# A change to a kernel

A Trainium2 kernel in raw Bass. Each change is traced through the code before it is run; then its result is given, and at the end why.

## The inputs

The reference program's inputs, by name, type and shape:

~~~text
x: float32 [1, 128, 256]
ctx_1024: float32 [1, 12544, 256]
mask_BxS2_ff1: float32 [1, 12544]
mask_BxSxS2_bk0: bool [1, 128, 12544]
L0_xattn_gamma_x: float32 [256]
L0_xattn_beta_x: float32 [256]
L0_xattn_gamma_l: float32 [256]
L0_xattn_beta_l: float32 [256]
L0_xattn_Wq: float32 [256, 512]
L0_xattn_Wkv: float32 [256, 1024]
L0_xattn_Wo: float32 [512, 256]
L0_attn_W_in: float32 [1024, 256]
L0_attn_conv_w: float32 [512, 1, 4]
L0_attn_conv_b: float32 [512]
L0_attn_A_log: float32 [512, 16]
L0_attn_D: float32 [512]
L0_attn_W_out: float32 [256, 512]
L0_ffn_shared_w1: float32 [256, 1024]
L0_ffn_shared_b1: float32 [1024]
L0_ffn_shared_w2: float32 [1024, 256]
L0_ffn_shared_b2: float32 [256]
L0_ffn_router_w: float32 [256, 8]
L0_ffn_router_b: float32 [8]
L0_ffn_exp_w1: float32 [8, 256, 1024]
L0_ffn_exp_b1: float32 [8, 1024]
L0_ffn_exp_w2: float32 [8, 1024, 256]
L0_ffn_exp_b2: float32 [8, 256]
L1_xattn_wq: float32 [256, 256]
L1_xattn_bq: float32 [256]
L1_xattn_wk: float32 [256, 256]
L1_xattn_bk: float32 [256]
L1_xattn_wv: float32 [256, 256]
L1_xattn_bv: float32 [256]
L1_attn_time_mix_k: float32 [1, 1, 256]
L1_attn_time_mix_v: float32 [1, 1, 256]
L1_attn_time_mix_r: float32 [1, 1, 256]
L1_attn_time_mix_g: float32 [1, 1, 256]
L1_attn_time_decay: float32 [16]
L1_attn_time_faaaa: float32 [16]
L1_attn_W_r: float32 [256, 256]
L1_attn_W_k: float32 [256, 256]
L1_attn_W_v: float32 [256, 256]
L1_attn_W_g: float32 [256, 256]
L1_attn_W_o: float32 [256, 256]
L1_attn_ln_w: float32 [256]
L1_attn_ln_b: float32 [256]
L1_ffn_W1: float32 [8, 256, 1024]
L1_ffn_b1: float32 [8, 1024]
L1_ffn_W2: float32 [8, 1024, 256]
L1_ffn_b2: float32 [8, 256]
L1_ffn_Wr: float32 [256, 8]
L1_ffn_br: float32 [8]
L2_xattn_ln_g: float32 [256]
L2_xattn_ln_b: float32 [256]
L2_xattn_w_in: float32 [1024, 256]
L2_xattn_wp_w1: float32 [128, 256]
L2_xattn_wp_b1: float32 [128]
L2_xattn_wp_ln_g: float32 [128]
L2_xattn_wp_ln_b: float32 [128]
L2_xattn_wp_w2: float32 [3, 128]
L2_xattn_wp_b2: float32 [3]
L2_xattn_w_out: float32 [256, 1024]
L2_xattn_b_out: float32 [256]
L2_attn_W_in: float32 [256, 1024]
L2_attn_W_conv: float32 [512, 1, 4]
L2_attn_b_conv: float32 [512]
L2_attn_W_xproj: float32 [512, 48]
L2_attn_W_dt: float32 [16, 512]
L2_attn_b_dt: float32 [512]
L2_attn_A_log: float32 [512, 16]
L2_attn_D: float32 [512]
L2_attn_W_out: float32 [512, 256]
L2_ffn_w1: float32 [256, 128]
L2_ffn_b1: float32 [128]
L2_ffn_w2: float32 [128, 8]
L2_ffn_b2: float32 [8]
L2_ffn_expert_W: float32 [8, 256, 256]
L2_ffn_expert_b: float32 [8, 256]
L3_attn_Wq: float32 [256, 256]
L3_attn_bq: float32 [256]
L3_attn_Wk: float32 [256, 256]
L3_attn_bk: float32 [256]
L3_attn_Wv: float32 [256, 256]
L3_attn_bv: float32 [256]
L3_ffn_W1: float32 [8, 256, 1024]
L3_ffn_b1: float32 [8, 1024]
L3_ffn_W2: float32 [8, 1024, 256]
L3_ffn_b2: float32 [8, 256]
~~~

## The kernel

This version passes the check below. Parts that the changes do not touch are left out, as marked.

~~~python
from contextlib import ExitStack
import numpy as np
import concourse.bass as bass
from concourse import mybir
P = 128
DIM = 256
DC = DIM // P
BANK = 512
EPS = 1e-5
ALU = mybir.AluOpType
ACT = mybir.ActivationFunctionType
AX = mybir.AxisListType
# ... lines 13 to 16 left out
TILES = 7
CHUNK = TILES * P
# ... lines 19 to 29 left out
class Stage:
# ... lines 31 to 37 left out
    def sb(self, name, shape, dt=F32):
        return self.memory.enter_context(self.nc.sbuf_tensor(f"{self.name}_{name}", shape, dt))
    def psum(self, name, banks=1):
        shape = [P, BANK] if banks == 1 else [P, banks, BANK]
        return self.memory.enter_context(self.nc.psum_tensor(f"{self.name}_{name}", shape, F32))
    def sem(self, name):
        if name not in self.sems:
            self.sems[name] = self.memory.enter_context(self.nc.semaphore(f"{self.name}_{name}"))
        return self.sems[name]
    def counted(self, name):
        if name not in self.sems:
            self.unstarted.append(self.sem(name))
        return self.sems[name]
    def __exit__(self, *e):
        if e[0] is None:
            engines = (self.nc.sync, self.nc.gpsimd, self.nc.scalar, self.nc.vector)
            ending = [self] + self.outer
            for n, numbers in enumerate(runs_of(s.num for stage in ending for s in stage.sems.values())):
# ... lines 56 to 66 left out
    S.unstarted = []
def after(eng, sem, n):
    eng.wait_ge(sem, n + 1)
class Link:
    def __init__(self, eng, sem):
        self.eng, self.sem, self.n = eng, sem, 0
# ... lines 73 to 78 left out
        self.sem, self.total = sem, 0
# ... lines 80 to 82 left out
def run_ahead(eng, steps, first, both, second, started=False):
# ... lines 84 to 90 left out
def norm_vector(dve, link, S, tag, x, xn, w, rows=P):
# ... lines 92 to 99 left out
def norm_scalar(act, S, tag, w, rows=P):
    act.wait_ge(S.sem(tag + "_var"), 1)
    act.activation(w[:rows, 9:10], w[:rows, 8:9], ACT.Sqrt).then_inc(S.sem(tag + "_std"), 1)
def turn_tensor(pe, S, tag, xn, ps, ident, ready=None):
    pe.wait_ge(S.sem(ready or tag + "_xn"), 1)
    for c in range(DC):
        last = pe.transpose(ps[:, c * P:(c + 1) * P], xn[:, c * P:(c + 1) * P], ident[:, :])
# ... lines 107 to 132 left out
class ExpertWeights:
    def __init__(self, nc, name, pairs, depth=4, small=()):
        self.S, self.pairs, self.depth = Stage(nc, name + "w"), pairs, depth
# ... lines 136 to 140 left out
    def load(self, sp, e):
        S, k = self.S, e % self.depth
        first, second = self.pairs[e]
        if e >= self.depth:
            sp.wait_ge(S.sem("h"), e - self.depth + 1)
        sp.dma_start(self.w1[k][:, :, :], by_rows(first)).then_inc(S.sem(f"w1_{k}"), 16)
# ... lines 147 to 164 left out
    def hidden(self, pe, e, bank, x, banks=2):
        S, k, last = self.S, e % self.depth, None
# ... lines 167 to 175 left out
        S, last = self.S, None
# ... lines 177 to 182 left out
    def output(self, pe, e, hT, out, whole=True):
        S, k, last = self.S, e % self.depth, None
# ... lines 185 to 188 left out
        for f in range(8):
            last = pe.matmul(out, hT[:, f, :], self.w2[k][:, f, :], start=(whole and f == 0), stop=(whole and f == 7),
                             skip_group_check=not whole)
# ... lines 192 to 194 left out
        self.S = Stage(nc, name)
# ... lines 196 to 210 left out
def l3_attn(nc, A, R):
    H, HD = 16, 16
    R.experts = ExpertWeights(nc, "l3f", [(A["L3_ffn_W1"][e], A["L3_ffn_W2"][e]) for e in range(8)], small=[
        ("b1r", [64, P], [(slice(0, 64), A["L3_ffn_b1"].rearrange("e (f p) -> (e f) p", p=P))]),
        ("b2", [8, DIM], [(slice(0, 8), A["L3_ffn_b2"])])])
# ... lines 216 to 264 left out
def l3_ffn(nc, A, R):
    E, FF = 8, 1024
    FC = FF // P
    LIM = 24
    X = R.experts
    with Stage(nc, "l3f") as S:
        S.ends_with(X.S, R.ahead.S)
        b1 = S.sb("b1", [P, E, FC])
# ... lines 273 to 282 left out
        py = [S.psum(f"py{b}") for b in range(2)]
        with S.nc.Block() as block:
# ... lines 285 to 288 left out
            def _(dve):
# ... lines 290 to 293 left out
                dve.tensor_copy(b1[:, :, :], pm[:, 0:E * FC].rearrange("p (e f) -> p e f", e=E)).then_inc(
# ... lines 295 to 350 left out
class KeyStats:
    DEPTH = 4
# ... lines 353 to 355 left out
    def __init__(self, nc, S, A, R, mem, rows):
        def sb(name, shape, dt=F32):
            return mem.enter_context(nc.sbuf_tensor(f"{S.name}_stats_{name}", shape, dt))
        self.total, self.minus = [sb(n, [P, R.keys // P]) for n in ("total", "minus")]
        self.junk = [sb(f"junk{t}", [P, DIM]) for t in range(self.BY_SCALAR)]
        self.S, self.R, self.M = S, R, R.keys // CHUNK
# ... lines 362 to 369 left out
        self.bank = mem.enter_context(nc.psum_tensor(f"{S.name}_stats_bank", [P, BANK], F32))
    def sem(self, n):
        return self.S.sem("stats_" + n)
# ... lines 373 to 387 left out
    def squares_about_mean(self, act, m):
        b, first = m % self.DEPTH, m * TILES
# ... lines 390 to 398 left out
        act.activation(self.minus[:, both], self.total[:, both], ACT.Copy, scale=-1.0 / DIM).then_inc(self.sem("minus"), 1)
# ... lines 400 to 406 left out
        at = self.pieces[k]
        last = at.stop // TILES
        dve.wait_ge(self.sem("read"), last)
        for first, stop in self.parts[k]:
# ... lines 411 to 422 left out
        at = self.pieces[k]
# ... lines 424 to 426 left out
        at = self.pieces[k]
        dve.wait_ge(self.sem("root"), k + 1)
        dve.reciprocal(self.R.rs[:, at], self.gap[:, at]).then_inc(self.sem("columns"), 1)
    def turn(self, pe, k):
        at = self.pieces[k]
        pe.wait_ge(self.sem("columns"), k + 1)
        pe.transpose(self.bank[0:at.stop - at.start, k * P:(k + 1) * P], self.R.rs[:, at], self.R.ident[:, :]).then_inc(
            self.sem("turned"), 1)
    def copy(self, dve, k):
        n = self.pieces[k].stop - self.pieces[k].start
        dve.wait_ge(self.sem("turned"), k + 1)
        dve.tensor_copy(self.rows[k][0:n, :], self.bank[0:n, k * P:(k + 1) * P]).then_inc(self.sem("copied"), 1)
    def store(self, sp, k):
        at = self.pieces[k]
# ... lines 441 to 443 left out
class KeyPassLoads:
    def __init__(self, nc, S, A, R):
        self.S = S
# ... lines 447 to 453 left out
    def sem(self, n):
        return self.S.counted("max_" + n)
    def keys(self, sp, b, i):
        sp.dma_start(self.raw[b][:, :, :], self.raw_src[bass.ds(2 * i + b, 1)].squeeze(0)).then_inc(self.sem(f"raw{b}"), 16)
    def factors(self, sp, b, i):
        sp.dma_start(self.rs[b][:, :], self.rs_src[bass.ds(2 * i + b, 1)].broadcast_to([P, MAX_CHUNK])).then_inc(
# ... lines 460 to 464 left out
def rotated_keys(nc, S, A, R, qb, w_k, bias_k, other, top, chunks, seed, loads):
# ... lines 466 to 472 left out
    with ExitStack() as mem:
        def sb(name, shape, dt=F32):
            return mem.enter_context(nc.sbuf_tensor(f"{S.name}_max_{name}", shape, dt))
        def ps(name, banks=1):
            shape = [P, BANK] if banks == 1 else [P, banks, BANK]
            return mem.enter_context(nc.psum_tensor(f"{S.name}_max_{name}", shape, F32))
# ... lines 479 to 488 left out
        sem = lambda n: S.counted("max_" + n)
        number = lambda b, i: 2 * i + b
        with nc.Block() as block:
# ... lines 492 to 531 left out
            def _(dve):
                dve.wait_ge(S.sem("max_started"), 3)
                def scale(b, i):
                    after(dve, sem(f"raw{b}"), (i + 1) * 32)
                    dve.tensor_tensor(xin[b][:, :, :], raw[b][:, :, :],
                                      rs[b][:, :].unsqueeze(1).broadcast_to([P, DC, MAX_CHUNK]), ALU.mult).then_inc(
# ... lines 538 to 595 left out
            def _(act):
# ... lines 597 to 602 left out
                def round_keys(b, i, p):
# ... lines 604 to 606 left out
                    act.activation(kb[b][:, p::2, :], kf[b][:, p::2, :], ACT.Copy).then_inc(
                        sem(f"kb{b}"), 1)
                def copy_scores(b, i, p):
                    after(act, sem(f"scored{b}"), 2 * i + p + 1)
                    after(act, sem(f"folded{p}"), number(b, i) + 1 + p)
                    for h in range(0, HEADS, 2):
                        act.activation(near[p][:, h:h + 2, :], psc[:, h:h + 2, 0:MAX_CHUNK], ACT.Copy).then_inc(
# ... lines 614 to 699 left out
STACK = 16 * len(PARTS_OF_K)
# ... lines 701 to 722 left out
        self.S, self.rows, self.qT, self.copies = S, rows, qT, copies
# ... lines 724 to 748 left out
class KeyChunks:
    def __init__(self, nc, S, A, R, mem, heads, kc, kt_src, v_src, project, masks):
        def sb(name, shape, dt=F32):
            return mem.enter_context(nc.sbuf_tensor(f"{S.name}_att_{name}", shape, dt))
        self.S, self.masks, self.wide = S, masks, heads == 8
# ... lines 754 to 767 left out
        sem = lambda n: self.S.counted("att_" + n)
# ... lines 769 to 776 left out
def attend(nc, S, R, heads, per_chunk, q, chunks, w_v, bias_v, top, masks, O, sums, last_tile=None, side=None):
# ... lines 778 to 785 left out
    with mem:
        def sb(name, shape, dt=F32):
            return mem.enter_context(nc.sbuf_tensor(f"{S.name}_att_{name}", shape, dt))
# ... lines 789 to 807 left out
        sem = lambda n: S.counted("att_" + n)
# ... lines 809 to 826 left out
        with nc.Block() as block:
# ... lines 828 to 853 left out
            def _(dve):
                if wide:
                    dve.tensor_copy(top_wide[:, :, :], top[:, :].unsqueeze(2).broadcast_to([P, heads, P])).then_inc(
# ... lines 857 to 948 left out
            def _(pe):
# ... lines 950 to 1034 left out
                for i in range(steps):
                    for t in range(0, per_body, 2):
                        if t + 2 < per_body:
                            begin(i, t + 2)
                        elif i + 1 < steps:
# ... lines 1040 to 1045 left out
            @block.gpsimd
            def _(pool):
                start_counts(pool, S)
                pool.sem_inc(S.sem("counts_started"), 1)
SPLIT = CHUNK // 2
PAIRS = 2 * TILES
# ... lines 1052 to 1057 stand in the diff
    def __init__(self, nc, S, A, R, mem, src=None, halves=False, spare=None):
        def sb(name, shape, dt=F32):
            return mem.enter_context(nc.sbuf_tensor(f"{S.name}_side_{name}", shape, dt))
        self.S, self.per_chunk = S, 2 if halves else 1
        if spare is None:
            self.xin, self.rest = sb("xin", [P, DC, CHUNK]), sb("rest", [P, DC, CHUNK])
# ... lines 1064 to 1071 left out
    def sem(self, n):
        return self.S.counted("side_" + n)
# ... lines 1074 to 1085 left out
    def high(self, act, i, b, c):
# ... lines 1087 to 1093 left out
        act.activation(self.parts(b)[:, 0, c, :], self.kf[:, c, :], ACT.Copy).then_inc(self.sem("high"), 1)
    def middle(self, act, i, b):
        after(act, self.sem("rest"), 2 * i + b + 1)
        act.activation(self.parts(b)[:, 1], self.rest[:, :, :], ACT.Copy).then_inc(self.sem("middle"), 1)
    def middle_half(self, act, i, b, c):
        after(act, self.sem("rest"), 2 * (2 * i + b) + c + 1)
        act.activation(self.parts(b)[:, 1, c, :], self.rest[:, c, :], ACT.Copy).then_inc(self.sem("middle"), 1)
# ... lines 1101 to 1130 left out
        self.vin, self.mrow = sb("first_vin", [P, DC * CHUNK]), sb("first_mrow", [P, CHUNK])
# ... lines 1132 to 1136 left out
class Heads16:
    def __init__(self, nc, S, A, R, masks):
        self.nc, self.S, self.A, self.R, self.keyed = nc, S, A, R, masks == "key"
        first = R.first
        self.high, self.kt = [first.high], [first.kt]
        if self.keyed:
            self.vin = [first.vin[:, :].rearrange("p (c k) -> p c k", c=DC)]
            self.mrow = [first.mrow]
            self.mask_src = R.mask_bias.rearrange("o (n k) -> n o k", k=CHUNK)
        else:
            self.vin = [first.vin[:, :].rearrange("p (t d) -> p t d", t=TILES)]
# ... lines 1148 to 1150 left out
        self.v_src = A["ctxT"].rearrange("(c p) (n k) -> n p c k", p=P, k=CHUNK) if self.keyed else A["ctx"].rearrange(
            "(n t p) d -> n p t d", t=TILES, p=P)
    def allocate(self, mem, q_rows, proj):
        nc, S = self.nc, self.S
        def sb(name, shape, dt=F32):
            return mem.enter_context(nc.sbuf_tensor(f"{S.name}_{name}", shape, dt))
        self.q_rows, self.proj = q_rows, proj
        self.high.append(sb("high1", [P, DC, CHUNK], BF16))
        self.vin.append(sb("vin1", [P, DC, CHUNK] if self.keyed else [P, TILES, DIM]))
        self.kt.append(sb("kt1", [STACK + 3, 16, CHUNK], BF16))
        if self.keyed:
            self.mrow.append(sb("mrow1", [P, CHUNK]))
# ... lines 1163 to 1169 stand in the diff
        return self.S.counted("fl_" + n)
    def load_high(self, sp, i, b):
        src, sem = self.high_src[bass.ds(i * 2 + b, 1)].squeeze(0), self.sem(f"high{b}")
        sp.dma_start(self.high[b][:, :, 0:SPLIT], src[:, :, 0:SPLIT]).then_inc(sem, 16)
        sp.dma_start(self.high[b][64:P, :, SPLIT:], src[0:64, :, SPLIT:]).then_inc(sem, 16)
# ... lines 1175 to 1178 left out
    def load_mask(self, sp, i, b):
        src = self.mask_src[bass.ds(i * 2 + b, 1)].squeeze(0)
        if self.keyed:
            sp.dma_start(self.mrow[b][:, :], src.broadcast_to([P, CHUNK])).then_inc(self.sem(f"mrow{b}"), 16)
# ... lines 1183 to 1187 left out
    def ones_rows(self, sp, b):
        sp.dma_start(self.kt[b][STACK:STACK + 3, :, :], self.R.ones_row.unsqueeze(0).broadcast_to(
# ... lines 1190 to 1197 left out
    def run(self, lead, q, qb, qb_turned, O, bias):
        nc, S, R, keyed, sem, q_rows = self.nc, self.S, self.R, self.keyed, self.sem, self.q_rows
# ... lines 1200 to 1203 left out
        high, vin, kt, mrow = self.high, self.vin, self.kt, self.mrow
# ... lines 1205 to 1207 left out
        def exists(i, b, n):
            return not isinstance(i, int) or 2 * i + b + n < C
# ... lines 1210 to 1220 left out
        def ring_items(more):
            items = []
            for j in range(PAIRS):
                items += [("quad", 2 * j), ("quad", 2 * j + 1)]
                if keyed and j % 2 == 0 and j // 2 + 1 < TILES:
# ... lines 1226 to 1231 stand in the diff
                    items.append(("factors", 0))
# ... lines 1233 to 1239 stand in the diff
            return (full if exists(i, b, 1) else short).index(item)
        def unit_list(i, b, t, late):
            slot = (t, late)
            found = [(*ahead(i, b, 1), AHEAD_UNITS + n) for n, at in enumerate(LATE_TILES) if at == slot and exists(i, b, 1)]
            return found + [(*ahead(i, b, 2), n) for n, at in enumerate(EARLY_TILES) if at == slot and exists(i, b, 2)]
        with mem:
            def sb(name, shape, dt=F32):
                return mem.enter_context(nc.sbuf_tensor(f"{S.name}_{name}", shape, dt))
# ... lines 1248 to 1254 left out
            ring, pm = self.ring, self.pm
            rows_dram = nc.dram_tensor(f"{S.name}_top_rows", (3, H, P), BF16, kind="Internal").ap()
            o_sb = F[:, :].rearrange("p (s q) -> p s q", s=4)
            rec, out = sb("rec", [P, H]), sb("out", [P, H, 16])
            top_at = DIM if keyed else 0
            if keyed:
                w_v = self.proj
            with nc.Block() as block:
                @block.sync
                def _(sp):
# ... lines 1265 to 1279 left out
                    def body(i, b):
                        m = 2 * i + b
                        i1, b1 = ahead(i, b, 1)
                        i2, b2 = ahead(i, b, 2)
                        if exists(i, b, 2):
# ... lines 1285 to 1288 left out
                        if exists(i, b, 1):
                            if keyed:
                                after(sp, filled, N * m + full.index(("values", TILES - 1)) + 1)
                            else:
                                after(sp, sem(f"v{b1}"), i1)
                            sp.sem_inc(S.sem("values_begun"), 1)
                            self.load_values(sp, i1, b1)
                            after(sp, weighed, PAIRS * m + begun)
                            sp.sem_inc(S.sem("stack_begun"), 1)
                            self.load_stack(sp, i1, b1)
                            top_to_rows(i1, b1)
                    bodies(sp, body)
                @block.vector
                def _(dve):
                    lead.vector(dve)
                    dve.wait_ge(S.sem("constants"), 7)
                    def mask_bias(i, b):
# ... lines 1306 to 1314 stand in the diff
                            after(dve, sem(f"mrow{b}"), (i + 1) * 16 if keyed else i + 1)
                            after(dve, sem("max_read"), units * m)
                            if not isinstance(m, int) or m > 1:
                                after(dve, sem("gap"), m - 1)
                        after(dve, sem(f"maxima{x % 2}"), units // 2 * m + x // 2 + 1)
                        dve.sem_inc(S.sem("max_begun"), 1)
                        dve.tensor_tensor_reduce(junk[x % 2][:, :, :], pm[x % 2][:, :, 0:SPLIT],
                                                 mrow[b][:, :].rearrange("p (s k) -> p s k", s=2), 1.0,
                                                 top[1 - b][:, x:x + 1], ALU.add, ALU.max,
                                                 top[b][:, x:x + 1]).then_inc(sem("max_read"), 1)
                    def split_top(i, b, count):
                        m = 2 * i + b
                        k = 0
                        def link(ins):
                            nonlocal k
                            k += 1
                            ins.then_inc(sem("split_link"), 1)
                            after(dve, sem("split_link"), m * 5 + k)
                        after(dve, sem("rows_out"), m * 16)
                        after(dve, taken, count)
                        for n in range(3):
                            link(dve.tensor_copy(parts[:, n, :], topT[:, :]))
                            if n < 2:
                                link(dve.tensor_tensor(topT[:, :], topT[:, :], parts[:, n, :], ALU.subtract))
                        dve.sem_inc(sem("split"), 1)
                    if not keyed:
# ... lines 1341 to 1349 stand in the diff
                    dve.wait_ge(S.sem("zeroed"), 1)
                    def body(i, b):
                        m = 2 * i + b
                        i1, b1 = ahead(i, b, 1)
# ... lines 1354 to 1361 stand in the diff
                                dve.tensor_tensor(gap[:, :], top[b][:, :], top[b1][:, :], ALU.subtract).then_inc(
                                    sem("gap"), 1)
                            if t == GAP_TILE and not keyed and exists(i, b, 2):
                                mask_bias(*ahead(i, b, 2))
                            for unit in unit_list(i, b, t, 0) + unit_list(i, b, t, 1):
                                maximum(*unit)
                            if t == SPLIT_TILE and exists(i, b, 1):
                                at = full.index(("values", TOP_PAIR // 2 + 1) if keyed else ("top", 0))
                                split_top(i1, b1, N * (m + 1) + at + 1)
# ... lines 1371 to 1379 left out
                    rows = ring[0][:, :].rearrange("p (h f) -> p h f", f=32)
                    link(dve.reciprocal(rec[:, :], rows[:, :, 16]))
                    link(dve.tensor_tensor(out[:, :, :], rows[:, :, 0:16],
                                           rec[:, :].unsqueeze(2).broadcast_to([P, H, 16]), ALU.mult))
                    dve.tensor_tensor(R.x[:, :], R.x[:, :], out[:, :, :].rearrange("p h d -> p (h d)"), ALU.add)
                @block.scalar
                def _(act):
                    lead.scalar(act)
                    q.queue(act)
                    act.sem_inc(taken, N - first + 1)
                    def quad(i, b, n, at):
# ... lines 1391 to 1393 left out
                        after(act, filled, N * (m + 1) + at + 1)
                        into, scores = pt[(TILES * 4 * b + n) % PROBS][:, :, :], ring[at % 3][:, :].rearrange("p (k q) -> p k q", q=P)
                        if keyed:
# ... lines 1397 to 1400 left out
                            ins = act.activation(into, scores, ACT.Exp)
                        ins.then_inc(taken, 1)
                    def values(b, t, bank):
                        return act.activation(v[b][:, t, :, 0:16], bank[:, 0:DIM].rearrange("p (h d) -> p h d", h=H),
                                              ACT.Copy)
# ... lines 1406 to 1413 stand in the diff
                    def body(i, b):
                        m = 2 * i + b
                        i1, b1 = ahead(i, b, 1)
# ... lines 1417 to 1422 stand in the diff
                                               ACT.Exp).then_inc(sem("fac"), 1)
                            if kind != "quad":
                                after(act, filled, N * (m + 1) + at + 1)
                            if kind == "values":
                                copied = values(b if n else b1, n, ring[at % 3])
                            has_top = exists(i, b, 1) and (kind == "top" or (kind == "values" and n == TOP_PAIR // 2 + 1))
                            if has_top:
                                after(act, sem("split"), m + 1)
# ... lines 1431 to 1436 stand in the diff
                    act.activation(fac[:, 0, 0:1], R.ident[:, 0:1], ACT.Exp)
                    bodies(act, body)
                @block.tensor
                def _(pe):
                    lead.tensor(pe)
                    pe.sem_inc(filled, N - first + 1)
# ... lines 1443 to 1445 left out
                    def value_unit(i, b, t, bank):
                        if t == 0:
                            after(pe, sem(f"vin{b}"), (i + 1) * 16)
                        for d in range(DC):
                            last = pe.matmul(bank[:, 0:DIM], vin[b][:, d, t * P:(t + 1) * P], w_v[:, d, :],
                                             start=(d == 0), stop=(d == DC - 1))
                        return last
                    def max_unit(i, b, x):
# ... lines 1454 to 1459 left out
                        for side, stationary in enumerate((qb, qb_turned)):
# ... lines 1461 to 1465 left out
                    def turn_top(i, b, bank):
                        after(pe, sem("max_read"), units * (2 * i + b + 1))
                        return pe.transpose(bank[0:H, top_at:top_at + P], top[b][:, :], R.ident[:, :])
                    def spread_factors(bank):
                        for g in range(4):
                            last = pe.transpose(bank[:, g * P:(g + 1) * P],
                                                fac[:, 4 * g:4 * g + 4, :].rearrange("p h d -> p (h d)"),
# ... lines 1473 to 1489 stand in the diff
                        i1, b1 = ahead(i, b, 1)
                        at = place(i, b, ("quad", 2 * j))
                        items = full if exists(i, b, 1) else short
# ... lines 1493 to 1502 stand in the diff
                            kind, n = items[at]
                            bank = ring[at % 3]
                            after(pe, taken, N * (m + 1) + at - 2)
                            if kind == "values":
# ... lines 1507 to 1512 stand in the diff
                            last.then_inc(filled, 1)
                            at += 1
                    def weigh(i, b, j):
                        m = 2 * i + b
                        after(pe, taken, N * (m + 1) + place(i, b, ("quad", 2 * j + 1)) + 1)
                        if j == 0:
                            if not keyed:
                                after(pe, sem(f"v{b}"), i + 1)
                            after(pe, sem("rescaled"), m + 1)
                        for n in (2 * j, 2 * j + 1):
                            for k in range(4):
                                last = pe.matmul(O[32 * k:32 * k + 17, n % 4 * P:(n % 4 + 1) * P],
                                                 v[b][:, n // 4, 4 * (n % 4) + k, :], pt[(TILES * 4 * b + n) % PROBS][:, k, :], start=False,
                                                 stop=False, skip_group_check=True)
                        last.then_inc(weighed, 1)
                    pe.wait_ge(S.sem("queries"), 2)
                    for x in range(units):
                        if x == units // 2:
# ... lines 1531 to 1537 stand in the diff
                    for x in range(AHEAD_UNITS // 2):
                        max_unit(0, 1, x)
                    q.wait(pe)
                    pe.wait_ge(S.sem("ones_rows"), 32)
                    group(0, 0, 0)
                    group(0, 0, 1)
# ... lines 1544 to 1546 left out
                    def body(i, b):
                        i1, b1 = ahead(i, b, 1)
                        for t in range(TILES):
                            for j in (2 * t + 2, 2 * t + 3):
                                if j < PAIRS:
                                    group(i, b, j)
                                elif exists(i, b, 1):
                                    group(i1, b1, j - PAIRS)
# ... lines 1555 to 1589 left out
def l3_xattn(nc, A, R):
    H = 16
    R.ahead = AheadWeights(nc, "l3aw", [
        ("w", [P, DC, 3 * DIM], [((slice(None), slice(None), slice(n * DIM, (n + 1) * DIM)), by_rows(A[f"L3_attn_{name}"]))
                                 for n, name in enumerate(("Wq", "Wk", "Wv"))]),
        ("bias", [P, 3 * DIM], [((slice(None), slice(n * DIM, (n + 1) * DIM)), A[f"L3_attn_{name}"].partition_broadcast(P))
                                for n, name in enumerate(("bq", "bk", "bv"))])])
    with R.heads_last.S as S:
# ... lines 1598 to 1601 left out
        R.ident16 = S.sb("ident16", [P, P], BF16)
        qT = S.sb("qT", [P, DC * P])
        q_rows = [S.sb(f"q_rows{b}", [STACK + 3, 16, P], BF16) for b in range(2)]
        O = S.psum("O")
        with ExitStack() as keep:
# ... lines 1607 to 1610 left out
            class Lead:
# ... lines 1612 to 1625 left out
                def vector(self, dve):
                    link = Link(dve, S.sem("dve_link"))
                    norm_vector(dve, link, S, "n", R.x[:, :], xn[:, :], nw)
                    dve.tensor_copy(R.ident16[:, :], R.ident[:, :]).then_inc(S.sem("ident16"), 1)
# ... lines 1630 to 1634 left out
                def tensor(self, pe):
                    turn_tensor(pe, S, "n", xn, pt, R.ident)
                    pe.wait_ge(S.sem("ident16"), 1)
            heads.run(Lead(), q, qb, qb_turned, O, None)
def masked_queries(dve, S, qT, qb, qb_turned, head_mask):
    for c in range(DC):
        dve.scalar_tensor_tensor(
            qb[c][:, :, :], qT[:, c * P:(c + 1) * P].unsqueeze(1).broadcast_to([P, 8, P]), 0.25,
            head_mask[:, :].unsqueeze(2).broadcast_to([P, 8, P]), ALU.mult, ALU.mult).then_inc(S.sem("masked_q"), 1)
# ... lines 1644 to 1647 left out
def turned_queries(act, S, qb, qb_turned):
    act.wait_ge(S.sem("masked_q"), 2)
    act.activation(qb_turned[1][0:64, :, :], qb[1][64:P, :, :], ACT.Copy).then_inc(S.sem("queries_last"), 1)
    act.activation(qb_turned[1][64:P, :, :], qb[1][0:64, :, :], ACT.Copy).then_inc(S.sem("queries_last"), 1)
# ... lines 1652 to 1659 left out
def l1_xattn(nc, A, R):
    H = 16
    R.folded = FoldedKeys(nc, A, R.first.vin)
    R.early = DecayWeights(nc, A)
    with R.heads.S as S:
# ... lines 1665 to 1671 left out
        q_rows = [S.sb(f"q_rows{b}", [STACK + 3, 16, P], BF16) for b in range(2)]
# ... lines 1673 to 1723 left out
def l0_xattn(nc, A, R):
    H, HD, KC = 8, 64, 4
    INNER = H * HD
    R.ahead = AheadWeights(nc, "l0aw", [("w_in", [P, DC, 1024], [(slice(None), by_rows(A["L0_attn_W_in"]))])])
    with Stage(nc, "l0x") as S:
# ... lines 1729 to 1738 left out
        with ExitStack() as mem:
            def sb(name, shape, dt=F32):
                return mem.enter_context(nc.sbuf_tensor(f"l0x_{name}", shape, dt))
# ... lines 1742 to 1755 left out
            with nc.Block() as block:
                @block.sync
                def _(sp):
# ... lines 1759 to 1765 left out
                    for m in range(keys.DEPTH, M):
                        keys.load(sp, m)
                        if m == 7:
                            sp.dma_start(mask[:, :], A["mask_row"]).then_inc(S.sem("masks"), 16)
                            sp.dma_start(R.mask_col[:, :], A["mask_turned"]).then_inc(S.sem("masks"), 16)
# ... lines 1771 to 1787 left out
                def _(act):
# ... lines 1789 to 1804 left out
                    act.activation(vl[:, :, :], pv[:, :].rearrange("p (h d) -> p h d", h=H), ACT.Copy).then_inc(
# ... lines 1806 to 1809 left out
                    act.activation(bias_v[:, :], pbv[:, :], ACT.Copy).then_inc(S.sem("banks_read"), 1)
# ... lines 1811 to 1816 left out
                def _(dve):
# ... lines 1818 to 1820 left out
                    for m in range(M):
# ... lines 1822 to 1826 left out
                        if m == 1:
                            turn_vector(dve, S, "l", lT, pt)
                            dve.wait_ge(S.sem("columns"), 32)
                            dve.tensor_copy(bxb[:, :, :], bx[:, :].unsqueeze(2).broadcast_to([P, DC, P])).then_inc(
# ... lines 1831 to 1900 left out
                def _(pool):
                    link = Link(pool, S.sem("mask_link"))
                    pool.wait_ge(S.sem("masks"), 32)
# ... lines 1904 to 1914 left out
        with ExitStack() as mem:
            def sb(name, shape, dt=F32):
                return mem.enter_context(nc.sbuf_tensor(f"l0x_{name}", shape, dt))
# ... lines 1918 to 1925 left out
            with nc.Block() as block:
# ... lines 1927 to 1931 left out
                def _(dve):
# ... lines 1933 to 1936 left out
                    dve.tensor_copy(rec_wide[:, :, :, :], rec[:, :].rearrange("p (g c) -> p c g", g=2).unsqueeze(
                        3).broadcast_to([P, KC, 2, 64])).then_inc(S.sem("rec"), 1)
# ... lines 1939 to 1944 left out
                def _(act):
                    act.wait_ge(S.sem("rec_turned"), 1)
                    act.activation(rec_turned[:, :, :], pw[:, :].rearrange("p (s q) -> p s q", s=KC), ACT.Copy).then_inc(
# ... lines 1948 to 1972 left out
def l2_xattn(nc, A, R):
    H, HD = 8, 128
    W = H * HD
# ... lines 1976 to 1980 left out
    with Stage(nc, "l2x") as S:
# ... lines 1982 to 1987 left out
        b1, lg, lb = S.sb("b1", [H, HD]), S.sb("lg", [H, HD]), S.sb("lb", [H, HD])
# ... lines 1989 to 1997 left out
        with ExitStack() as mem:
            def sb(name, shape, dt=F32):
                return mem.enter_context(nc.sbuf_tensor(f"l2x_{name}", shape, dt))
# ... lines 2001 to 2008 left out
            pf = [mem.enter_context(nc.psum_tensor(f"l2x_kf{b}", [P, 2, BANK], F32)) for b in range(2)]
            pM = mem.enter_context(nc.psum_tensor("l2x_M", [P, 2, BANK], F32))
# ... lines 2011 to 2036 left out
            def seen(h):
                bank = (pM if h < 4 else pf[0])[:, h % 4 // 2, :]
                return bank[:, h % 2 * DIM:(h % 2 + 1) * DIM]
            with nc.Block() as block:
# ... lines 2041 to 2083 left out
                def _(dve):
# ... lines 2085 to 2138 left out
                    dve.tensor_tensor(qc, fqh, cs[:, :].unsqueeze(2).broadcast_to([P, H, HD]), ALU.subtract).then_inc(
# ... lines 2140 to 2208 left out
                def _(act):
# ... lines 2210 to 2226 left out
                    act.activation(fqT, heads(pf[1][:, :, :]), ACT.Copy).then_inc(S.sem("fqT"), 1)
# ... lines 2228 to 2240 left out
                    def out_weights(n):
                        act.wait_ge(S.sem("G"), n + 1)
                        act.activation(G[:, 4 * n:4 * n + 4, :], pf[n][:, :, :].rearrange("p a (b n) -> p (a b) n", n=DIM),
                                       ACT.Copy).then_inc(S.sem("G_copied"), 1)
# ... lines 2245 to 2249 left out
                def _(pe):
                    def project(i, b, turn=False):
                        if b == 0 and isinstance(i, int) and i == 0:
                            pe.wait_ge(folded.S.sem("first"), 16)
# ... lines 2254 to 2402 left out
        last = dve.tensor_tensor(xc[:, two, :], xc[:, two, :], sx[:, two, :], ALU.mult)
# ... lines 2404 to 2417 left out
def mamba(nc, A, R, name, weights, selective, experts=None):
    N3 = 16 + 2 * STATES
    with Stage(nc, name) as S:
# ... lines 2421 to 2439 left out
        pi, py = [S.psum(f"pi{n}") for n in range(2)], [S.psum(f"py{n}") for n in range(2)]
        pt, pg, po, pd = [S.psum(n) for n in ("pt", "pg", "po", "pd")]
        px = pt
        loads, first = Loads(S.sem("loads")), Loads(S.sem("first_loads"))
        with S.nc.Block() as block:
# ... lines 2445 to 2469 left out
            def _(dve):
# ... lines 2471 to 2476 left out
                dve.wait_ge(S.sem("first_loads"), first.total)
# ... lines 2478 to 2547 left out
            def _(act):
# ... lines 2549 to 2559 left out
                act.activation(alog[:, :, :], alog[:, :, :], ACT.Copy, scale=-1.0).then_inc(S.sem("a"), 1)
# ... lines 2561 to 2569 left out
            def _(pe):
# ... lines 2571 to 2595 left out
                def out_proj(c):
                    pe.wait_ge(S.sem("y"), c + 1)
                    return pe.matmul(po[:, 0:DIM], y[:, c, :], w_out[:, c, :], start=(c == 0), stop=(c == IC - 1),
                                     skip_group_check=True)
# ... lines 2600 to 2611 left out
    R.experts = ExpertWeights(nc, "l0f", [(A["L0_ffn_shared_w1"], A["L0_ffn_shared_w2"])] + [
        (A["L0_ffn_exp_w1"][e], A["L0_ffn_exp_w2"][e]) for e in range(8)], small=[
        ("b1r", [72, P], [(slice(0, 64), A["L0_ffn_exp_b1"].rearrange("e (f p) -> (e f) p", p=P)),
                          (slice(64, 72), A["L0_ffn_shared_b1"].rearrange("(f p) -> f p", p=P))]),
        ("b2", [8, DIM], [(slice(0, 8), A["L0_ffn_exp_b2"])]),
        ("b2s", [P, DIM], [(slice(0, P), A["L0_ffn_shared_b2"].partition_broadcast(P))]),
# ... lines 2618 to 2622 left out
    R.routed = RoutedWeights(nc, A)
    R.ahead = AheadWeights(nc, "l2aw", [("w_in", [P, DC, 1024], [
        ((slice(None), slice(None), slice(0, 512)), by_rows(A["L2_attn_W_in"])[:, :, 0:512])])])
# ... lines 2626 to 2629 left out
        self.S, self.A, self.H = Stage(nc, "l1a"), A, 16
        S = self.S
# ... lines 2632 to 2655 left out
        S = self.S
# ... lines 2657 to 2663 left out
        S = self.S
# ... lines 2665 to 2667 left out
        S, H = self.S, self.H
# ... lines 2669 to 2679 left out
def l1_attn(nc, A, R):
    H, HD = 16, 16
    E = R.early
    S = E.S
    with ExitStack() as banks:
        def psum(name, count=1):
            shape = [P, BANK] if count == 1 else [P, count, BANK]
            return banks.enter_context(nc.psum_tensor(f"l1a_{name}", shape, F32))
# ... lines 2688 to 2698 left out
        R.experts = X = ExpertWeights(nc, "l1f", [(A["L1_ffn_W1"][e], A["L1_ffn_W2"][e]) for e in range(8)], small=[
            ("b1r", [64, P], [(slice(0, 64), A["L1_ffn_b1"].rearrange("e (f p) -> (e f) p", p=P))]),
            ("b2", [8, DIM], [(slice(0, 8), A["L1_ffn_b2"])]),
            ("wr", [P, DC, 8], [(slice(0, P), by_rows(A["L1_ffn_Wr"]))]),
            ("br", [P, 8], [(slice(0, P), A["L1_ffn_br"].partition_broadcast(P))])])
        loads = Loads(S.sem("loads"))
        with S.nc.Block() as block:
# ... lines 2706 to 2760 left out
            def _(act):
# ... lines 2762 to 2764 left out
                for n in range(4):
                    for c in range(DC):
                        act.activation(xm[:, n, c, :], xp[:, c, 0:P], ACT.Copy, scale=omm[:, n, c:c + 1]).then_inc(
# ... lines 2768 to 2817 left out
def l0_ffn(nc, A, R):
    E, FF = 8, 1024
    FC = FF // P
    X = R.experts
    with Stage(nc, "l0f") as S:
        S.ends_with(X.S, R.ahead.S)
        b1 = S.sb("b1", [P, E + 1, FC])
# ... lines 2825 to 2833 left out
        py = [S.psum(f"py{b}") for b in range(2)]
        with S.nc.Block() as block:
# ... lines 2836 to 2840 left out
            def _(dve):
# ... lines 2842 to 2846 left out
                dve.tensor_copy(b1[:, :, :], pm[:, 0:(E + 1) * FC].rearrange("p (e f) -> p e f", f=FC)).then_inc(
# ... lines 2848 to 2903 left out
class FoldedKeys:
    W = 1024
    def __init__(self, nc, A, room):
        self.S, self.A = Stage(nc, "l2w"), A
        self.mean = room[:, 0:self.W]
        S = self.S
# ... lines 2910 to 2912 left out
        self.first = S.sb("first", [P, DC, CHUNK])
# ... lines 2914 to 2919 left out
    def load_first(self, sp, src):
        sp.dma_start(self.first[:, :, :], src).then_inc(self.S.sem("first"), 16)
    def spread(self, pool):
        S = self.S
        pool.wait_ge(S.sem("loads"), self.loads.total)
        n = P // 2
        pool.tensor_copy(self.bb[:, :, 0:n], self.b[:, :].unsqueeze(2).broadcast_to([P, DC, n])).then_inc(S.sem("bb"), 1)
# ... lines 2927 to 2929 left out
        S = self.S
# ... lines 2931 to 2939 left out
        S = self.S
# ... lines 2941 to 2948 left out
        S = self.S
# ... lines 2950 to 2958 left out
def l1_ffn(nc, A, R):
    E, FF = 8, 1024
    FC = FF // P
    F, X = R.folded, R.experts
    with Stage(nc, "l1f") as S:
        S.ends_with(X.S, R.early.S)
        b1 = S.sb("b1", [P, E, FC])
# ... lines 2966 to 2974 left out
        py = S.psum("py")
        with S.nc.Block() as block:
# ... lines 2977 to 2981 left out
            def _(dve):
# ... lines 2983 to 2987 left out
                dve.tensor_copy(b1[:, :, :], pb[:, 0, 0:E * FC].rearrange("p (e f) -> p e f", f=FC)).then_inc(
# ... lines 2989 to 2994 left out
                dve.tensor_copy(ohw[:, :, :], oh[:, 0:E].unsqueeze(2).broadcast_to([P, E, P])).then_inc(
# ... lines 2996 to 3001 left out
                for e in range(E):
# ... lines 3003 to 3005 left out
                    for n in range(2):
                        dve.tensor_tensor(masked[e % 2][:, n, :].rearrange("p (f t) -> p f t", t=P),
                                          ph[e % 3][:, n, :].rearrange("p (f t) -> p f t", t=P),
                                          own[:, e, :].unsqueeze(1).broadcast_to([P, 4, P]), ALU.mult).then_inc(
# ... lines 3010 to 3055 left out
        self.S, self.A = Stage(nc, "l2f"), A
        S, E = self.S, self.E
        self.w1, self.b1 = S.sb("w1", [P, DC, self.HID]), S.sb("b1", [P, 1])
# ... lines 3059 to 3070 left out
def l2_ffn(nc, A, R):
    W = R.routed
    E = W.E
    w1, b1, w2, b2, we, be = W.w1, W.b1, W.w2, W.b2, W.we, W.be
    with W.S as S:
# ... lines 3076 to 3081 left out
        py = S.psum("py", E // 2)
        with S.nc.Block() as block:
# ... lines 3084 to 3087 left out
            def _(dve):
# ... lines 3089 to 3093 left out
                dve.tensor_scalar(hT[:, :], ph[:, 0:P], b1[:, 0:1], 0.0, ALU.add, ALU.max).then_inc(S.sem("hT"), 1)
# ... lines 3095 to 3106 left out
            def _(act):
# ... lines 3108 to 3110 left out
                act.activation(ohT[:, :], ph[0:E, P:2 * P], ACT.Copy).then_inc(S.sem("ohT"), 1)
# ... lines 3112 to 3179 left out
def program(nc, A, x_name, y_name, layers):
    R = Residents()
    keys = A["ctx"].shape[0]
    R.keys = keys
    with ExitStack() as memory:
        def sb(name, shape, dt=F32):
            return memory.enter_context(nc.sbuf_tensor(name, shape, dt))
        R.x = sb("tokens", [P, DIM])
        R.ident = sb("ident", [P, P])
        R.count = sb("count", [P, 32])
        R.count8 = sb("count8", [P, 8])
        R.idx_down = sb("idx_down", [P, 8])
        R.rs = sb("rs", [P, keys // P])
        R.rs_row = nc.dram_tensor("scratch_rs", (1, keys), F32, kind="Internal").ap()
        R.KT = nc.dram_tensor("scratch_KT", (4, P, keys), F32, kind="Internal").ap()
        R.KS = nc.dram_tensor("scratch_KS", (3 * DC, P, keys), BF16, kind="Internal").ap()
        R.K1 = nc.dram_tensor("scratch_K1", (DC, P, keys), F32, kind="Internal").ap()
        R.mask_col = sb("mask_col", [P, keys // P])
        R.mask_bias = nc.dram_tensor("scratch_mask", (1, keys), F32, kind="Internal").ap()
        R.ones_row = nc.dram_tensor("scratch_ones", (1, CHUNK), BF16, kind="Internal").ap()
# ... lines 3200 to 3245 left out
~~~

## The check

Each version is built for the chip and then run in the instruction-level simulator with its race detector on. The run must end, and the outputs must be finite and agree with the reference within bounds. A version can fail by a data race, a semaphore race, a deadlock, NaN or inf, wrong values, a read of memory that it has not written, or a refusal by the build. The simulator fills memory that was never written with NaN and refuses most reads of bytes that still belong to an earlier tile. The race detector takes semaphore waits and drains, with what follows from them, as order. Queue order serves between TensorE's matmuls and transposes, except in the row-tile case below; on another engine it does not order a compute instruction's write after an earlier compute instruction's read, whatever the distance. It also counts as data races, when nothing orders them, two engines on one PSUM bank and 32-partition quadrant, reads included; two matmuls from different row tiles of one tiling mode into one bank and quadrant; and two Pool instructions in which different Q7 cores both read or both write the same 16 partitions, the cores being counted from each operand's start partition. A wait on an engine's compute instruction covers its earlier compute instructions. Most reads of SBUF or PSUM bytes last written under another tensor's name are refused, padding included.

## Change 1, to the kernel above

~~~diff
--- before.py
+++ after.py
@@ -1052,6 +1052,7 @@
 AHEAD_UNITS = 11
 LATE_TILES, EARLY_TILES = ((0, 0), (0, 0), (0, 1), (1, 0), (1, 0)), (
     (2, 0), (2, 0), (3, 0), (3, 0), (4, 0), (4, 0), (5, 0), (5, 0), (6, 0), (6, 0), (6, 1))
+MASK_PAIRS, MASK_TILES, LAID = (3, 5, 7), ((0, 1, 2), (3, 4), (5, 6)), 1
 GAP_TILE, TOP_PAIR, SPLIT_TILE, FACTOR_PAIR = 2, 8, 3, 9
 PROBS = 8
 class SplitKeys:
@@ -1163,7 +1164,7 @@
         else:
             self.mrow = [sb(f"mrow{b}", [P, CHUNK], BF16) for b in range(2)]
             self.mq = [sb(f"mq{b}", [P, CHUNK], U8) for b in range(2)]
-            self.mtile = [sb(f"mtile{b}", [P, CHUNK], BF16) for b in range(2)]
+            self.mturned = [sb(f"mturned{b}", [P, TILES, P], BF16) for b in range(2)]
         self.ring = [mem.enter_context(nc.psum_tensor(f"{S.name}_ring{u}", [P, BANK], F32)) for u in range(3)]
         self.pm = [mem.enter_context(nc.psum_tensor(f"{S.name}_pm{u}", [P, 2, BANK], F32)) for u in range(2)]
     def sem(self, n):
@@ -1226,6 +1227,8 @@
                     items.append(("values", j // 2 + 1))
                 elif keyed and j % 2 == 0 and more:
                     items.append(("values", 0))
+                if not keyed and j in MASK_PAIRS and more:
+                    items.append(("masks", MASK_PAIRS.index(j)))
                 if not keyed and j == TOP_PAIR and more:
                     items.append(("top", 0))
                 if j == FACTOR_PAIR and more:
@@ -1233,7 +1236,9 @@
             return items
         full, short = ring_items(True), ring_items(False)
         N = len(full)
-        first = 2 if keyed else 1
+        first = 2 if keyed else 1 + len(MASK_PAIRS)
+        first_top = N - 2 if keyed else N - 1
+        laid = S.sem("fl_laid")
         taken, filled, weighed = [S.sem(f"fl_{n}") for n in ("taken", "filled", "weighed")]
         begun = PROBS // 2
         def place(i, b, item):
@@ -1306,9 +1311,6 @@
                         after(dve, sem(f"mq{b}"), (i + 1) * 16)
                         dve.tensor_scalar(mrow[b][:, :], self.mq[b][:, :], -1.0, MASK_BIG, ALU.add,
                                           ALU.mult).then_inc(sem(f"mrow{b}"), 1)
-                    def mask_tiles(i, b):
-                        after(dve, sem(f"mrow{b}"), i + 1)
-                        dve.tensor_copy(self.mtile[b][:, :], mrow[b][:, :]).then_inc(sem(f"mtile{b}"), 1)
                     def maximum(i, b, x):
                         m = 2 * i + b
                         if x == 0:
@@ -1341,9 +1343,8 @@
                         mask_bias(0, 0)
                     for x in range(units):
                         maximum(0, 0, x)
-                    split_top(0, 0, N - first + 1)
+                    split_top(0, 0, first_top + 1)
                     if not keyed:
-                        mask_tiles(0, 0)
                         mask_bias(0, 1)
                     for x in range(AHEAD_UNITS):
                         maximum(0, 1, x)
@@ -1354,8 +1355,6 @@
                         after(dve, weighed, PAIRS * m + begun - 1)
                         after(dve, taken, N * m + full.index(("factors", 0)) + 1)
                         dve.tensor_tensor(O[:, :], O[:, :], F[:, :], ALU.mult).then_inc(sem("rescaled"), 1)
-                        if not keyed and exists(i, b, 1):
-                            mask_tiles(i1, b1)
                         for t in range(TILES):
                             if t == GAP_TILE and exists(i, b, 1):
                                 after(dve, sem("max_read"), units * (m + 2))
@@ -1406,8 +1405,22 @@
                     def top_rows(bank):
                         act.activation(topT[:, :], bank[0:H, top_at:top_at + P], ACT.Copy, scale=-1.0).then_inc(
                             taken, 1)
-                    after(act, filled, N - first + 1)
-                    top_rows(ring[(N - first) % 3])
+                    def turned_masks(b, g, bank):
+                        tiles = MASK_TILES[g]
+                        act.activation(self.mturned[b][:, tiles[0]:tiles[-1] + 1, :], bank[:, 0:len(tiles) * P].rearrange(
+                            "p (t q) -> p t q", q=P), ACT.Copy).then_inc(taken, 1)
+                    def lay_mask(i, b, t):
+                        bank = ring[place(i, b, ("quad", 4 * t + LAID)) % 3]
+                        act.activation(bank[:, :].rearrange("p (k q) -> p k q", q=P),
+                                       self.mturned[b][:, t, :].unsqueeze(1).broadcast_to([P, 4, P]),
+                                       ACT.Copy).then_inc(laid, 1)
+                    if not keyed:
+                        for g in range(len(MASK_PAIRS)):
+                            after(act, filled, N - first + g + 1)
+                            turned_masks(0, g, ring[(N - first + g) % 3])
+                        lay_mask(0, 0, 0)
+                    after(act, filled, first_top + 1)
+                    top_rows(ring[first_top % 3])
                     if keyed:
                         after(act, filled, N)
                         values(0, 0, ring[(N - 1) % 3]).then_inc(taken, 1)
@@ -1417,6 +1430,11 @@
                         for at, (kind, n) in enumerate(full if exists(i, b, 1) else short):
                             if kind == "quad":
                                 quad(i, b, n, at)
+                            if kind == "quad" and not keyed and n % 4 == 3:
+                                if n + 1 < 4 * TILES:
+                                    lay_mask(i, b, n // 4 + 1)
+                                elif exists(i, b, 1):
+                                    lay_mask(i1, b1, 0)
                             if kind == "quad" and n == 2 * FACTOR_PAIR - 3 and exists(i, b, 1):
                                 after(act, sem("gap"), m + 1)
                                 act.activation(fac[:, :, :], gap[:, :].unsqueeze(2).broadcast_to([P, H, 32]),
@@ -1431,6 +1449,8 @@
                                 top_rows(ring[at % 3])
                             elif kind == "values":
                                 copied.then_inc(taken, 1)
+                            if kind == "masks":
+                                turned_masks(b1, n, ring[at % 3])
                             if kind == "factors":
                                 after(act, sem("rescaled"), m + 1)
                                 act.activation(F[:, :], ring[at % 3][:, :], ACT.Copy).then_inc(taken, 1)
@@ -1473,17 +1493,22 @@
                                                 R.ident[:, :])
                         return last
                     def quad(i, b, n, bank):
-                        t = n // 4
+                        t, ready = n // 4, not keyed and n % 4 == LAID
                         for k in range(4):
                             h = 4 * (n % 4) + k
                             last = pe.matmul(bank[:, k * P:(k + 1) * P], kt[b][:, h, t * P:(t + 1) * P],
-                                             q_rows[b][:, h, :], start=(k == 0), stop=(keyed and k == 3),
-                                             skip_group_check=True)
-                        if not keyed:
-                            last = pe.matmul(bank[:, :].rearrange("p (k q) -> p k q", q=P),
-                                             self.mtile[b][:, t * P:(t + 1) * P],
-                                             R.ident16[:, :].unsqueeze(1).broadcast_to([P, 4, P]), start=False,
+                                             q_rows[b][:, h, :], start=(k == 0 and not ready),
+                                             stop=((keyed or ready) and k == 3), skip_group_check=True)
+                        if not keyed and not ready:
+                            last = pe.matmul(bank[:, :].rearrange("p (k q) -> p k q", q=P), R.ident16[:, :],
+                                             self.mturned[b][:, t, :].unsqueeze(1).broadcast_to([P, 4, P]), start=False,
                                              stop=True, skip_group_check=True)
+                        return last
+                    def turn_masks(i, b, g, bank):
+                        after(pe, sem(f"mrow{b}"), i + 1)
+                        for k, t in enumerate(MASK_TILES[g]):
+                            last = pe.matmul(bank[:, k * P:(k + 1) * P], mrow[b][:, t * P:(t + 1) * P],
+                                             R.ident16[:, :], start=True, stop=True)
                         return last
                     def group(i, b, j):
                         m = 2 * i + b
@@ -1493,10 +1518,11 @@
                         if j == 0:
                             after(pe, sem(f"kt{b}"), (i + 1) * 16 * len(PARTS_OF_K))
                             after(pe, sem(f"rows{b}"), (i + 1) * 16)
-                            if not keyed:
-                                after(pe, sem(f"mtile{b}"), i + 1)
                         for n in (2 * j, 2 * j + 1):
-                            after(pe, taken, N * (m + 1) + at + n - 2 * j - 2)
+                            if not keyed and n % 4 == LAID:
+                                after(pe, laid, TILES * m + n // 4 + 1)
+                            else:
+                                after(pe, taken, N * (m + 1) + at + n - 2 * j - 2)
                             quad(i, b, n, ring[(at + n - 2 * j) % 3]).then_inc(filled, 1)
                         at += 2
                         while at < len(items) and items[at][0] != "quad":
@@ -1507,6 +1533,8 @@
                                 last = value_unit(i if n else i1, b if n else b1, n, bank)
                             if exists(i, b, 1) and (kind == "top" or (kind == "values" and n == TOP_PAIR // 2 + 1)):
                                 last = turn_top(i1, b1, bank)
+                            if kind == "masks":
+                                last = turn_masks(i1, b1, n, bank)
                             if kind == "factors":
                                 after(pe, sem("fac"), m + 1)
                                 last = spread_factors(bank)
@@ -1531,7 +1559,11 @@
                             pe.wait_ge(S.sem("masked_q"), 2)
                             pe.wait_ge(S.sem("queries_last"), 2)
                         max_unit(0, 0, x)
-                    turn_top(0, 0, ring[(N - first) % 3]).then_inc(filled, 1)
+                    if not keyed:
+                        for g in range(len(MASK_PAIRS)):
+                            turn_masks(0, 0, g, ring[(N - first + g) % 3]).then_inc(filled, 1)
+                        after(pe, taken, first_top - 2)
+                    turn_top(0, 0, ring[first_top % 3]).then_inc(filled, 1)
                     if keyed:
                         pe.wait_ge(S.sem("late_loads"), lead.late.total)
                         value_unit(0, 0, 0, ring[(N - 1) % 3]).then_inc(filled, 1)
~~~

### Trace

1. Hunks in order.
- Constants: `MASK_PAIRS`, `MASK_TILES`, `LAID = 1`.
- `mtile` is replaced by `mturned[b]`, [P, 7, 128] bf16, the same 1792 bytes per partition.
- `ring_items` gains three "masks" items for the unkeyed case. `first` becomes 4, and `first_top` and semaphore `fl_laid` are new.
- DVE: `mask_tiles` and its `mtile` increments go.
- ACT: `turned_masks` (ring bank to `mturned`, increments `taken`) and `lay_mask` (`mturned` to ring bank, increments `laid`), in the prologue and the body.
- PE: `quad` uses start=False for n % 4 == 1. `turn_masks` is new, the `mtile` wait goes, and a `laid` wait replaces the `taken` wait of laid quads. The prologue turns three mask groups.

2. Item positions, unkeyed full list. Quads 0..7 stand at 0..7, masks0 at 8, quads 8..11 at 9..12, masks1 at 13, quads 12..15 at 14..17, masks2 at 18, quads 16,17 at 19,20, top at 21, quads 18,19 at 22,23, factors at 24, quads 20..27 at 25..32. So N = 33, and 33 % 3 = 0, which keeps bank = at % 3 across chunks. `ring` holds three one-bank tensors. The short list has 28 items and serves only the last chunk, whose positions are 0..27.

3. Prologue counts. PE and ACT start `filled` and `taken` at N - first + 1 = 30. The `after` helper adds 1, so ACT waits `filled` for 30 + g + 1 at g = 0, 1, 2, namely 31, 32, 33. PE raises to 31, 32, 33 through the three `turn_masks`. PE then waits `taken` at first_top - 2 + 1 = 31, which is the read of g = 0 in bank 29 % 3 = 2, and turns the top into bank 32 % 3 = 2. ACT waits `filled` for 34. The totals reach 34 = N + 1, as the steady counts expect. No count is off here.

4. Does the `laid` count match? Quad 1 of chunk 0 waits for 0 + 0 + 1 + 1 = 2. Assuming that the count starts at 1 like the other `after` counters, the prologue lay gives 2. Tile t of chunk m waits 7m + t + 2. The body lays tiles 1..6 after quads 3, 7, ..., 23, then tile 0 of the next chunk after quad 27, so seven per chunk. The starting increment for `fl_laid` is not among the printed lines: it is taken with `S.sem("fl_laid")`, as `taken` is, while `taken` receives an explicit `act.sem_inc(taken, ...)`. A starting value of 0 would leave quad 1 waiting for 2 with only one lay made, since the next lay follows ACT's quad 3. That would be a hang. `sem("fl_...")` counters go through `counted`. A later line, or a name already registered in the left-out part, would be needed to start it; `sem` of class Heads16 maps to "fl_" + n through `counted`, but `S.sem` does not append to `unstarted`. How `weighed`, taken the same way, is started is also not printed, and lines 1443 to 1445 and 1391 to 1393 are left out. This place stays open on the printed lines; whichever way it falls, ACT's first lay is issued before PE comes to this wait.

5. Operand legality. `turn_masks` has stationary `mrow` [query, key] in bf16 and moving `ident16`, giving [key, query] in fp32. Quad output is [key, query] too, and `ident16` stationary with `mturned` moving gives the mask itself. `lay_mask` writes fp32 PSUM from bf16 SBUF, which ScalarE may do. `mturned` is filled before the first read, tiles 0..6 by groups 3 + 2 + 2.

6. Which order stands behind the ACT write into a ring bank? In the prologue the last group is g = 2: bank (29 + 2) % 3 = 1. ACT issues `turned_masks(0, 2, ring[1])`, which reads columns 0:256 of ring[1]. The next instruction is `lay_mask(0, 0, 0)`, and `place(0, 0, ("quad", 1))` = 1, so it writes all 512 columns of ring[1]. The read increments `taken`, but ACT waits on nothing between the two. Its next wait, on `filled`, comes after the lay.

7. Could some other chain order them? PE's `after(pe, taken, first_top - 2)` covers g = 0 only, and it cannot gate an ACT instruction issued without a wait. Only ScalarE queue order is left. The check states that on an engine other than TensorE this does not order a write after an earlier read. The two touch the same bytes, bank 1, columns 0:256, on all 128 partitions. That is an unordered pair on every schedule.

8. Is the body the same? After ACT's quad 3, `lay_mask(i, b, 1)` writes the bank of quad 5, at = 5, bank 2. Its previous reader is ACT's exp of quad 2, at = 2. ACT's quad 3 waits `filled` for item 3, whose PE wait on `taken` covers item 0 only. Item 2's read is not covered by printed lines. For quad 25 (at 30) the previous item is 27, and the lay comes after quad 23 at 28, whose fill covers item 25. The same gap repeats, subject to lines 1391 to 1393.

9. Reads of `mturned` after its write on the same ACT queue: g = 0 writes tile 0, the lay reads it two instructions later with no wait. The Trainium skill measures a stale same-engine read only for adjacent instructions, a ScalarE accumulator case included. This is weaker than step 7.

10. Written bits under start=False. In steady state the item three before each laid quad is quad 26, 2, 7, 11, 15, 19 or 22, each setting all 512 columns, so the add works. In chunk 0, bank 1 was last written by `turn_masks` g = 2 with `start=True` on both 128-column pieces. The second start clears the bits of the whole bank in all quadrants, so only columns 128:256 stay set. Quad 1 then overwrites the laid mask in columns 0:128 and 256:512. The PSUM page of the Trainium skill says ScalarE writes do not set the bits. Heads 4, 6 and 7 lose the mask for tile 0 of chunk 0.

11. Weighing. The unordered read and write of ring[1] on ScalarE occurs first, on every schedule, and involves printed lines only. The lost mask would show later. The possible missing start of `fl_laid` would also come after the race's two instructions. The forecast is a data race in the prologue, between the ACT read in `turned_masks(0, 2, ...)` and the ACT write in `lay_mask(0, 0, 0)`.

Verdict before the run: it fails with a data race (chance of passing: 4 in 100).

### Result

The version failed with a data race.

~~~text
RaceCondition: Single-core race (core 0)
READ(l3x_mturned0) without proper synchronization with prior op WRITE(l3x_mturned0) which is Activation instruction #1502, but this READ is only synchronized with Activation instructions through #1494.
Prior Instruction I-16253 : ACT Activation wait:S[l3x_fl_filled]>=31 out=[dt.bfloat16@l3x_mturned0_set:[[896, 128], [1, 384]]] in=[dt.float32@l3x_ring2_set:[[512, 128], [1, 384]], 0, 1, 0] func=ActivationFunctionType.Copy  update:S[l3x_fl_taken]++1
Current Instruction I-16258 : ACT Activation out=[dt.float32@l3x_ring1_set:[[512, 128], [1, 512]]] in=[dt.bfloat16@l3x_mturned0_set:[[896, 128], [0, 4], [1, 128]], 0, 1, 0] func=ActivationFunctionType.Copy  update:S[l3x_fl_laid]++1
~~~

## Trying a fix

Step 9 holds: I-16258 in lay_mask reads l3x_mturned0, which #1502 (I-16253, turned_masks g = 0) wrote; the read is ordered only through #1494. One `taken` wait inside lay_mask cures that and steps 6 and 8. Steps 4 and 10 need a starting `laid` count and full-bank bits.

~~~diff
--- before.py
+++ after.py
@@ -1387,4 +1387,6 @@
                     q.queue(act)
                     act.sem_inc(taken, N - first + 1)
+                    if not keyed:
+                        act.sem_inc(laid, 1)
                     def quad(i, b, n, at):
                         m = 2 * i + b
@@ -1411,5 +1413,7 @@
                             "p (t q) -> p t q", q=P), ACT.Copy).then_inc(taken, 1)
                     def lay_mask(i, b, t):
-                        bank = ring[place(i, b, ("quad", 4 * t + LAID)) % 3]
+                        at = place(i, b, ("quad", 4 * t + LAID))
+                        bank = ring[at % 3]
+                        after(act, taken, N * (2 * i + b + 1) + at - 2)
                         act.activation(bank[:, :].rearrange("p (k q) -> p k q", q=P),
                                        self.mturned[b][:, t, :].unsqueeze(1).broadcast_to([P, 4, P]),
@@ -1507,7 +1511,9 @@
                     def turn_masks(i, b, g, bank):
                         after(pe, sem(f"mrow{b}"), i + 1)
-                        for k, t in enumerate(MASK_TILES[g]):
+                        tiles = MASK_TILES[g]
+                        for k in range(4):
+                            t = tiles[min(k, len(tiles) - 1)]
                             last = pe.matmul(bank[:, k * P:(k + 1) * P], mrow[b][:, t * P:(t + 1) * P],
-                                             R.ident16[:, :], start=True, stop=True)
+                                             R.ident16[:, :], start=(k == 0), stop=(k == 3), skip_group_check=True)
                         return last
                     def group(i, b, j):
~~~

The first lay waits for `taken` 33, so all three turned_masks are finished; each later lay waits for the read three items earlier, which ACT has already issued, so it cannot deadlock. Quad 1 finds `laid` at 2 and every column's bit set in ring[1]. The risks are a start of `laid` that the left-out lines already give, which would make the count one too high, and a hazard around `mrow` or `mturned` that the first race hid. Neither looks likely. Chance of passing: 80 in 100.

The patched version passed the check.

The pass confirms that the ScalarE wait orders both the `mturned` read and the bank rewrite; it is a check pass, not a run on a chip. The patch cures the fault and keeps laid masks. At some lays, such as quad 9's in the full list, the wait covers the quad just issued, and `turn_masks` gains repeat matmuls. Neither the `laid` start nor the full-bank fill was tested alone.

## Why change 1 failed

The check's rule decides: it takes semaphore waits and drains as order, and ScalarE queue order alone does not carry a read after a write. The waits on `filled` between the two instructions count PE's fills, not ScalarE's copies. Before the change these lines had no such pair: VectorE filled `mtile`, and PE waited on its semaphore.

Chip harm from this pair is unclear. Two activations lie between writer and reader. The VectorE page of the Trainium skill reports that one intervening op removed the staleness measured between VectorE ops; that is no figure for this ScalarE pair.

The trace in hindsight. The trace forecast a data race, but chose another pair. Steps 6 and 7 picked the read and rewrite of `ring[1]`; the reported pair is the one in step 9, on the same `lay_mask` instruction. The `ring[1]` gap is real in the code and is closed by the same wait.

Step 9: "the lay reads it two instructions later" is false; g = 1 and g = 2 lie between, so it is the third activation after. "This is weaker than step 7" is false: it is the reported race. The fix section's "Step 9 holds" is therefore right only about the missing wait. Step 11 forecasts the `ring[1]` pair and says that it "occurs first"; that is false, as both pairs meet at the same lay and the check reported the other. Step 5: "`mturned` is filled before the first read" holds in queue order only.

Step 4 left the start of `laid` open. The patched version adds `act.sem_inc(laid, 1)` and passes; a hang without it is likely but was not run. Step 10 recounts correctly. The patched version lacks that fault, since g = 2 now fills all four pieces of its bank, repeating tile 6, with `start=(k == 0)`. Step 8's gap in the body, which rests in part on lines left out, is closed by the new wait too.

To carry over. When a change adds an instruction that reads a buffer which earlier instructions of the same engine filled, and the engine is not TensorE, look for a wait or a drain that orders the read after the fill, directly or through another engine. Count the value of the wait, and check the read after write as carefully as the write after read on the output.
